# A change to a kernel

A Trainium2 kernel in raw Bass. Each change is traced through the code before it is run; then its result is given, and at the end why.

## The inputs

The reference program's inputs, by name, type and shape:

~~~text
x: float32 [32, 128, 128]
ctx_1024: float32 [32, 128, 128]
mask_BxS2_ff0: float32 [32, 128]
g_xattn: float32 [1]
g_ffn: float32 [1]
L0_xattn_wq: float32 [128, 128]
L0_xattn_bq: float32 [128]
L0_xattn_wk: float32 [128, 128]
L0_xattn_bk: float32 [128]
L0_xattn_wv: float32 [128, 128]
L0_xattn_bv: float32 [128]
L0_xattn_wo: float32 [128, 128]
L0_xattn_bo: float32 [128]
L0_ffn_gate_w: float32 [128, 8]
L0_ffn_w1: float32 [8, 128, 512]
L0_ffn_w3: float32 [8, 128, 512]
L0_ffn_w2: float32 [8, 512, 128]
~~~

## The kernel

This version passes the check below. Parts that the changes do not touch are left out, as marked.

~~~python
from contextlib import ExitStack
import numpy as np
import concourse.bass as bass
from concourse import mybir
P = 128
F32 = mybir.dt.float32
BF16 = mybir.dt.bfloat16
I32 = mybir.dt.int32
U32 = mybir.dt.uint32
ALU = mybir.AluOpType
ACT = mybir.ActivationFunctionType
AX = mybir.AxisListType
H = 16
WINDOW, GLOBAL = 32, 16
MASKED = -1e36
EPS = 1e-5
PARTS = 3
def build(nc, x, ctx_in, mask_in, g_xattn, g_ffn, wq, bq, wk, bk, wv, bv, wo, bo, gate_w, w1, w3, w2, out):
    B, S, D = x.shape
    E, _, F = w1.shape
    assert S == P and D == P
    DK = D // H
    T = B * S
    GB = 4
    NG = B // GB
    GT = GB * S
    FC = F // P
    SCALE = float(1.0 / np.sqrt(DK))
    QUART = S // 4
# ... lines 30 to 32 left out
    ROWS_K = WIN_AT[0] + ROWS_W + PARTS * DK
    ROWS_M = WIN_AT[1] + ROWS_W + PARTS * DK
    ROWS_X = ROWS_M + PARTS
    assert WINDOW == QUART and 2 * GLOBAL == QUART and ROWS_K + PARTS <= WIN_AT[1] and ROWS_X <= P
    PRODUCTS = tuple((i, 2 * PARTS - 1 - j) for n in range(PARTS, 0, -1) for i, j in zip(range(n), reversed(range(n))))
    HB = GB
    QW = P // HB
    NB = H // HB
# ... lines 41 to 50 stand in the diff
    YRING = 4
    mask_d = nc.dram_tensor("mask_parts_scratch", (PARTS, T), BF16, kind="Internal").ap()
    rows_d = nc.dram_tensor("expert_rows_scratch", (E * CAP + E * P, XW), F32, kind="Internal").ap()
    z_d = nc.dram_tensor("sums_scratch", (T + 2 * E * P, D), F32, kind="Internal").ap()
    with ExitStack() as stack:
        def sb(name, shape, dt=F32):
            return stack.enter_context(nc.sbuf_tensor(name, shape, dt))
        def sem(name):
            return stack.enter_context(nc.semaphore(name))
        ps1 = stack.enter_context(nc.psum_tensor("ps_max_scores", [P, 2, 512], F32))
        ps2 = stack.enter_context(nc.psum_tensor("ps_scores", [P, NB, 512], F32))
        psm = stack.enter_context(nc.psum_tensor("ps_values", [P, 512], F32))
        psy = stack.enter_context(nc.psum_tensor("ps_out", [P, 512], F32))
        early = ExitStack()
        def sb_early(name, shape, dt=F32):
            return early.enter_context(nc.sbuf_tensor(name, shape, dt))
        stats = sb_early("stats", [P, B, 6])
        mv = sb_early("mv", [P, B, 2])
        rstd = sb_early("rstd", [P, B])
        std_x = sb_early("std_x", [P, B])
        shift = sb_early("shift", [P, B])
        cg = sb_early("cg", [P, 2, GB, D])
        xn = sb_early("xn", [P, 2, GB, D])
        xnT = sb_early("xnT", [P, 2, GT])
        ctxT = sb_early("ctxT", [P, 2, GT])
# ... lines 76 to 85 stand in the diff
        stays = sb("stays", [P, NT])
        behind = sb("behind", [P, NT], I32)
        tile_r = sb("tile_r", [P, NT], I32)
        assert E == NG and 2 * PARTS * GT * 2 == (2 * F + FC * D) * 4
        EW = 2 * F + FC * D
        w_sb_all = sb("w_all", [P, E, EW])
        parts = w_sb_all[:].bitcast(BF16).rearrange("p g (n t) -> p g n t", t=GT)
        ident = sb("ident", [P, P])
# ... lines 94 to 102 left out
        iota_t = sb("iota_t", [P, NT])
# ... lines 104 to 106 left out
        minus_half = sb("minus_half", [P, GB])
        xs_all = sb("xs", [P, B, XE])
        xs = xs_all[:, :, 0:D]
# ... lines 110 to 112 left out
        gate_c = sb("gate_c", [P, E + 1])
# ... lines 114 to 122 left out
        tg = sb("tg", [P, 2])
        mrow = sb("mrow", [B, S])
        mres = sb("mres", [B, S])
        mpart = sb("mpart", [B, PARTS, S], BF16)
        va = sb("va", [P, B, H, VW])
        qs = [sb(f"qs{u}", [P, H, GT], BF16) for u in range(2)]
        ks = [sb(f"ks{u}", [P, H, GT], BF16) for u in range(2)]
        pT = sb("pT", [P, H, S])
        rsplit = sb("rsplit", [P, 2, P // H, H])
        upper = rsplit[:].bitcast(BF16).rearrange("p u a (h w) -> p u a h w", w=2)
# ... lines 133 to 139 stand in the diff
        by_dim_ready = sem("by_dim_ready")
        small_loaded = sem("small_loaded")
# ... lines 142 to 175 left out
        mean_ready = sem("mean_ready")
        router_loaded = sem("router_loaded")
        router_turned = sem("router_turned")
        router_ready = sem("router_ready")
# ... lines 180 to 213 left out
        def project_sync(sp):
            x_v = x.rearrange("b s d -> s b d")
            def load_x(i):
                n = B // XCH
                sp.dma_start(xs[:, i * n:(i + 1) * n], x_v[:, i * n:(i + 1) * n]).then_inc(x_loaded[i], 16)
# ... lines 219 to 249 left out
        def window_rows(pool):
            half = QUART - GLOBAL
# ... lines 252 to 272 left out
            pool.affine_select(out=span, in_=span, compare_op=ALU.is_ge, fill=0.0, base=0,
                               pattern=[[0, half]], channel_multiplier=-1).then_inc(win_ready, 1)
# ... lines 275 to 279 left out
        def project_gpsimd(pool):
            pool.memset(ident[:], 0.0).then_inc(pool_step, 1)
            pool.memset(ident_b[:], 0.0).then_inc(pool_step, 1)
            pool.wait_ge(pool_step, 2)
            for m in (ident, ident_b):
                pool.affine_select(out=m[:], in_=m[:], compare_op=ALU.not_equal, fill=1.0, base=0,
# ... lines 286 to 292 stand in the diff
                                   w_sb[n][:].rearrange("p (h d) -> p d h", d=DK), scale, 0.0, ALU.mult, ALU.add)\
                    .then_inc(by_dim_ready, 1)
            pool.memset(va[:, :, :, DK:VW], 1.0)
# ... lines 296 to 324 left out
                               pattern=[[0, HB], [-1, 2 * QUART]], channel_multiplier=1).then_inc(pool_step, 1)
            pool.wait_ge(pool_step, 7)
# ... lines 327 to 333 stand in the diff
                    pool.memset(vst[:], 0.0).then_inc(vst_zeroed, 1)
                last_part(g)
            return last_part
        def project_scalar(act):
            for n, src in (("q", wq), ("k", wk), ("v", wv)):
                act.dma_start(w_sb[n][:], src).then_inc(proj_loaded, 16)
            act.dma_start(bq_col[:], bq.rearrange("(h d a) -> d h a", d=DK, a=1), allow_slow_non_contiguous=True)\
# ... lines 341 to 348 left out
            act.dma_start(wo_x[:, 0:D], wo).then_inc(router_loaded, 16)
            act.dma_start(bo_x[:, 0:D], bo.partition_broadcast(P)).then_inc(router_loaded, 16)
# ... lines 351 to 358 left out
            def copy_turned(g, u):
                act.wait_ge(ctx_turned, g + 1)
                nc.scalar.copy(ctxT[:, u], ps2[:, 1]).then_inc(turned_copied, 1)
                act.wait_ge(xn_turned, g + 1)
                nc.scalar.copy(xnT[:, u], ps2[:, 0]).then_inc(turned_copied, 1)
            def first_part(g, u):
                act.wait_ge(qk_done, g + 1)
                for s, b in enumerate((bqs_col, bk_col)):
                    ins = nc.scalar.activation(parts[:, g, (0, 2 * PARTS - 1)[s]], ps_qk(g, u)[:, s], ACT.Identity,
                                               bias=b[:, 0:1])
                ins.then_inc(qk_copied, 1)
            def normalise(g, u):
# ... lines 371 to 373 left out
                for j in range(GB):
                    b = g * GB + j
                    nc.scalar.activation(xn[:, u, j], xs[:, b], ACT.Identity, bias=shift[:, b:b + 1],
                                         scale=rstd[:, b:b + 1]).then_inc(xn_written, 1)
            normalise(0, 0)
            normalise(1, 1)
            std(1)
# ... lines 381 to 387 stand in the diff
            first_part(0, 0)
            act.wait_ge(mpart_ready, 1)
            act.dma_start(mask_d.rearrange("a (b s) -> b a s", s=S), mpart[:]).then_inc(mpart_stored, 16)
# ... lines 391 to 399 left out
            nc.scalar.activation(tg[:], gates[:], ACT.Tanh).then_inc(gates_ready, 1)
# ... lines 401 to 406 left out
        def project_vector(dve):
            def statistics(i):
                n = B // XCH
                dve.wait_ge(x_loaded[i], 16)
                for b in range(i * n, (i + 1) * n):
                    nc.vector.bn_stats(stats[:, b], xs[:, b]).then_inc(var_stats, 1)
# ... lines 413 to 416 left out
                nc.vector.tensor_scalar(mv[:, i * n:(i + 1) * n, 1], mv[:, i * n:(i + 1) * n, 1], EPS, None,
                                        ALU.add).then_inc(var_ready, 1)
            def invert(i):
# ... lines 420 to 423 left out
                nc.vector.scalar_tensor_tensor(out=shift[:, i * n:(i + 1) * n], in0=mv[:, i * n:(i + 1) * n, 0],
                                               scalar=-1.0, in1=rstd[:, i * n:(i + 1) * n],
                                               op0=ALU.mult, op1=ALU.mult).then_inc(shift_ready, 1)
            def fix(side):
                to = (qs, ks)[side][0][0:ROWS_X].rearrange("p h (b s) -> p (h b) s", s=S)
                nc.vector.tensor_copy(to, fixed[0:ROWS_X, side].unsqueeze(1).to_broadcast([ROWS_X, H * GB, S]))\
                    .then_inc(fixed_ready, 1)
# ... lines 431 to 437 stand in the diff
                dve.wait_ge(v_done, g + 1)
                nc.vector.tensor_tensor(
                    va[:, g * GB:(g + 1) * GB, :, 0:DK].rearrange("p b h d -> p (b h) d"),
                    psm[:].rearrange("p (c d) -> p c d", d=DK),
                    bv_row[:].unsqueeze(1).to_broadcast([P, GB, D]).rearrange("p b (h d) -> p b h d", h=H),
                    ALU.add).then_inc(v_copied, 1)
            def split(g, u):
# ... lines 445 to 448 left out
                for s, b in enumerate((bqs_col, bk_col)):
                    ins = nc.vector.scalar_tensor_tensor(
                        out=qkf[:, u, s], in0=ps_qk(g, u)[:, s], scalar=b[:, 0:1],
                        in1=parts[:, g, (0, 2 * PARTS - 1)[s]], op0=ALU.add, op1=ALU.subtract)
                ins.then_inc(split1, 1)
# ... lines 454 to 475 left out
        def project_tensor(pe):
            def turn(g, u, between=None):
# ... lines 478 to 480 left out
                for j in range(GB):
                    ins = nc.tensor.transpose(ps2[:, 1, j * P:(j + 1) * P], ctx_at(g)[:, j], ident[:])
                ins.then_inc(ctx_turned, 1)
# ... lines 484 to 486 left out
                for j in range(GB):
                    ins = nc.tensor.transpose(ps2[:, 0, j * P:(j + 1) * P], xn[:, u, j], ident[:])
                ins.then_inc(xn_turned, 1)
            def project(g, u):
# ... lines 491 to 498 left out
                for j in range(GB):
                    ins = nc.tensor.matmul(psm[:, j * P:(j + 1) * P], ctxT[:, u, j * P:(j + 1) * P],
                                           w_sb["v"][:], start=True, stop=True)
                ins.then_inc(v_done, 1)
            def turn_router():
                pe.wait_ge(router_loaded, 16 * ROUTER)
                pe.wait_ge(mean_ready, 2)
                nc.tensor.matmul(psy[:, 0:E], ident[:], gate_sb[:], start=True, stop=False)
                nc.tensor.matmul(psy[:, 0:E], minus_mean[:], gate_sb[:], start=False, stop=True)
                nc.tensor.transpose(psy[:, P:2 * P], wo_x[:, 0:D], ident[:])
                nc.tensor.transpose(psy[:, 2 * P:3 * P], bo_x[:, 0:D], ident[:]).then_inc(router_turned, 1)
            def project_gates(g, u):
                pe.wait_ge(router_ready, 2)
# ... lines 512 to 518 stand in the diff
            turn(0, 0, turn_router)
            turn(1, 1)
            pe.wait_ge(proj_loaded, 16 * PROJ)
            pe.wait_ge(by_dim_ready, 2)
            for g in range(NG - 2):
                project(g, g % 2)
                project_gates(g, g % 2)
                turn(g + 2, g % 2)
# ... lines 527 to 542 stand in the diff
        top_e = sb("top_e", [P, GB, 8], U32)
        ed = sb("ed", [P, GB])
        ed1 = sb("ed1", [P, GB])
        new_oh = sb("new_oh", [P, E])
        posf = sb("posf", [P, 2, GB])
        pos = sb("pos", [P, 2, 2, GB], U32)
# ... lines 549 to 566 left out
        out_done = sem("out_done")
        res_done = sem("res_done")
        wait_passed = [sem(f"wait_passed{e}") for e in range(2)]
# ... lines 570 to 577 stand in the diff
        odds_ready = sem("odds_ready")
        oh_ready = sem("oh_ready")
# ... lines 580 to 582 left out
        gates_written = sem("gates_written")
        pos_ready = sem("pos_ready")
        rows_ready = sem("rows_ready")
        scattered = [sem(f"scattered{u}") for u in range(2)]
        AHEAD = 3
        UNROLL = 2 * GB
# ... lines 589 to 595 left out
        class At:
            def __init__(self, it, c):
                self.it, self.c = it, c
                self.b = it * UNROLL + c
                self.g = it * (UNROLL // GB) + c // GB
                self.j = c % GB
                self.u = (c // GB) % 2
                self.half = it * (UNROLL // 2) + c // 2
                self.turn = it * (UNROLL // GB // 2) + c // GB // 2
                self.known = isinstance(it, int)
            def plus(self, n):
                return At(self.it, self.c + n)
            def exists(self):
                return not self.known or 0 <= self.b < B
            def is_past(self, n):
                return not self.known or self.b >= n
        def batches(eng, step):
            for c in range(UNROLL):
                step(At(0, c))
            with eng.Fori(1, 1 + LOOPS) as it:
                for c in range(UNROLL):
# ... lines 617 to 622 stand in the diff
                self.u = (at.c // GB - less) % 2
                self.half = at.it * (UNROLL // GB // 2) + (at.c // GB - less) // 2
                self.known = at.known
            def exists(self):
                return not self.known or 0 <= self.g < NG
            def is_past(self, n):
                return not self.known or self.g >= n
        def route(at, phase):
            g = Group(at, 1)
            return g if at.j == phase and g.exists() else None
        def stand_alone(eng):
            eng.sem_inc(wait_passed[eng is nc.gpsimd], 1)
        AFTER = At(B // UNROLL - 1, UNROLL)
        LAST = Group(AFTER, 1)
# ... lines 637 to 640 left out
        def begin_sums(sp, groups, n):
            sp.wait_ge(res_done, groups.stop * GB)
# ... lines 643 to 680 left out
        def attend_tensor(pe, project_group, project_gates):
# ... lines 682 to 685 left out
            def score_max(at, banks=range(NB)):
                col = at.j * S
                if at.j % 2 == 0 and 0 in banks:
                    pe.wait_ge(qk_loaded[at.u][at.j // 2], at.turn * (16 * LOADS) + 16 * LOADS)
# ... lines 690 to 698 left out
            def turn_max(at):
# ... lines 700 to 706 left out
                if at.is_past(4):
                    pe.wait_ge(res_done, at.b - 3)
                elif at.known and at.b == 0:
                    pe.wait_ge(router_ready, 4)
                nc.tensor.transpose(ps_np, rsplit[:, at.c % 2].rearrange("p a h -> p (a h)"), ident[:])\
                    .then_inc(npart_turned, 1)
            def score(at):
                col = at.j * S
                pe.wait_ge(nmax_loaded[at.c % 2], at.half * 16 + 16)
# ... lines 716 to 724 left out
            def values(at, half):
# ... lines 726 to 729 left out
                pe.wait_ge(exp_done, at.b * 2 + (half + 1))
                for second in range(2):
                    for j in range(HB):
                        i = half * HB + j
                        ins = nc.tensor.matmul(psm[j * QW:(j + 1) * QW, half * P:(half + 1) * P],
                                               vst[:, at.c % 2, i, second * QW:(second + 1) * QW],
                                               pT[:, 2 * i + second], start=(second == 0), stop=(second == 1))
                if half == 1:
                    ins.then_inc(pv_done, 1)
            def turn_values(at):
                pe.wait_ge(oT_ready, at.b + 1)
                for n in range(2):
                    ins = nc.tensor.transpose(psm[:, n * P:(n + 1) * P], oT[:, n * P:(n + 1) * P], ident[:])
                ins.then_inc(o_turned, 1)
            def turn_attn(at):
                pe.wait_ge(attn_ready, at.b + 1)
                if at.is_past(1):
                    pe.wait_ge(res_done, at.b)
                if at.plus(3).exists():
                    pe.wait_ge(npT_ready, at.b + 4)
                nc.tensor.transpose(ps_aT, attn[:].rearrange("p h d -> p (h d)"), ident[:]).then_inc(attn_turned, 1)
            def project(at, before=None):
# ... lines 752 to 754 left out
                nc.tensor.matmul(ps_y, attnT[:], wo_x[:], start=True, stop=True).then_inc(out_done, 1)
# ... lines 756 to 776 left out
            def late(t):
                if t == 5:
                    pe.wait_ge(rank_taken, NG - 1)
                    pe.wait_ge(res_done, B)
# ... lines 781 to 784 left out
            def step(at):
                last, ahead = at.plus(-1), at.plus(AHEAD)
                if at.exists():
                    score(at)
                if at.is_past(1) and last.exists():
                    turn_values(last)
                if ahead.exists():
                    score_max(ahead, range(0, 2))
                if at.plus(2).exists():
                    turn_max(at.plus(2))
                if at.exists():
                    values(at, 0)
                if ahead.exists():
                    score_max(ahead, range(2, 3))
                if at.is_past(1) and last.exists():
                    turn_attn(last)
                if at.exists():
                    values(at, 1)
                if ahead.exists():
                    score_max(ahead, range(3, 4))
                if at.is_past(1) and last.exists():
                    if (r := route(at, 2)):
                        project(last, lambda: ranks(r))
                    elif at.known and at.b == COUNTED:
                        project(last, lambda: count(EARLY))
                    else:
                        project(last)
# ... lines 812 to 829 left out
        def attend_scalar(act, first_part):
            def copy_max(at):
                act.wait_ge(npart_turned, at.b + 1)
                if at.is_past(2):
                    act.wait_ge(nmax_loaded[at.c % 2], at.half * 16)
                nc.scalar.copy(npT[:, at.c % 2], ps_np_upper[0:PARTS * H]).then_inc(npT_ready, 1)
# ... lines 836 to 839 left out
            def exps(at, n):
                act.wait_ge(scored, at.b * NB + (n + 1) * (NB // 2))
                if at.is_past(1):
# ... lines 843 to 846 left out
            def copy_values(at):
                act.wait_ge(pv_done, at.b + 1)
                nc.scalar.copy(oT[:], psm[:, 0:2 * P]).then_inc(oT_ready, 1)
# ... lines 850 to 868 stand in the diff
                nc.scalar.activation(ed[:], ed[:], ACT.Exp).then_inc(odds_ready, 1)
            def step(at):
                last, ahead = at.plus(-1), at.plus(AHEAD)
                if at.is_past(1) and last.exists():
                    copy_values(last)
                if at.exists():
                    exps(at, 0)
                    exps(at, 1)
                if (r := route(at, 3)):
                    odds(r)
                if at.plus(2).exists():
                    copy_max(at.plus(2))
# ... lines 881 to 891 stand in the diff
                if part == 0:
                    copy_values(AFTER.plus(-1))
                    square(AFTER.plus(-2))
                else:
                    copy_attn(AFTER.plus(-1))
# ... lines 897 to 906 stand in the diff
            first_part(NG - 1, 1)
            act.wait_ge(router_turned, 2)
            nc.scalar.copy(wo_x[:, D:XE], psy[:, 0:E + 1]).then_inc(router_ready, 1)
            nc.scalar.copy(bo_x[:, D:XE], psy[:, P:P + E + 1]).then_inc(router_ready, 1)
            for c in range(2):
                copy_max(At(0, c))
                load_max(At(0, c))
            batches(act, step)
            return after, late
        def attend_vector(dve, bias_v, split, take_gates):
# ... lines 917 to 924 left out
            def residual(at):
# ... lines 926 to 928 left out
                nc.vector.scalar_tensor_tensor(out=xs_all[:, at.b], in0=ps_y, scalar=tg[:, 0:1], in1=xs_all[:, at.b],
                                               op0=ALU.mult, op1=ALU.add).then_inc(res_done, 1)
# ... lines 931 to 942 left out
            def normalise(at):
                dve.wait_ge(o_turned, at.b + 1)
                nc.vector.reciprocal(rden[:], ps_on[:, :, DK]).then_inc(rden_ready, 1)
                dve.wait_ge(rden_ready, at.b + 1)
                nc.vector.tensor_tensor(attn[:], ps_on[:, :, 0:DK], rden[:].unsqueeze(2).to_broadcast([P, H, DK]),
                                        ALU.mult).then_inc(attn_ready, 1)
            gbe = [P, GB, E]
            kgbe = [P, 2, GB, E]
# ... lines 951 to 957 stand in the diff
                        nc.vector.max(top[:, j], lg[:, j]).then_inc(choice_step, 1)
                elif part == 1:
                    dve.wait_ge(choice_step, before + GB + 1)
                    if r.is_past(1):
                        dve.wait_ge(gates_written, r.g * 2)
                    stand_alone(dve)
                    for j in range(GB):
                        nc.vector.max_index(top_e[:, j], top[:, j], lg[:, j]).then_inc(choice_step, 1)
                    nc.vector.tensor_tensor(ed[:], top[:, :, 1], top[:, :, 0], ALU.subtract).then_inc(choice_step, 1)
                else:
                    dve.wait_ge(choice_step, before + 2 * GB + 2)
                    nc.vector.tensor_tensor(oh[:], iota_e[:].unsqueeze(1).unsqueeze(1).to_broadcast(kgbe),
                                            top_e[:, :, 0:2].rearrange("p b k -> p k b").unsqueeze(3).to_broadcast(kgbe),
                                            ALU.is_equal).then_inc(choice_step, 1)
# ... lines 972 to 979 stand in the diff
                                        cap_e[:].unsqueeze(1).to_broadcast(gbe), ALU.add).then_inc(rank_taken, 1)
                dve.wait_ge(rank_taken, r.g + 1)
            def places(r, part):
                if part == 0:
                    nc.vector.tensor_tensor(tmp[:], oh[:], rank[:].unsqueeze(1).to_broadcast(kgbe), ALU.mult)
                    nc.vector.tensor_reduce(new_oh[:], ohb[:].rearrange("p b e -> p e b"), AX.X, ALU.add)\
                        .then_inc(place_step, 1)
                elif part == 1:
                    dve.wait_ge(place_step, r.g * 4 + 1)
                    nc.vector.tensor_reduce(posf[:], tmp[:], AX.X, ALU.add).then_inc(place_step, 1)
                    nc.vector.tensor_tensor(oh_sum[:], oh_sum[:], new_oh[:], ALU.add).then_inc(oh_summed, 1)
                else:
                    dve.wait_ge(odds_ready, r.g + 1)
                    nc.vector.tensor_scalar(ed1[:], ed[:], 1.0, None, ALU.add).then_inc(place_step, 1)
                    dve.wait_ge(place_step, r.g * 4 + 3)
                    nc.vector.reciprocal(ed1[:], ed1[:]).then_inc(place_step, 1)
            def step(at):
                last, ahead = at.plus(-1), at.plus(AHEAD)
                out = last if at.is_past(1) and last.exists() else None
                chosen, placed = route(at, 1), route(at, 3)
                if out:
                    normalise(out)
                if at.known and at.b == B - 1:
                    for loaded in w_loaded:
                        dve.wait_ge(loaded, 16 * 3 * E // WEIGHTS)
                    dve.wait_ge(scored, (B - GB) * NB)
                    for t in range(2):
                        copy_weights(dve, t, t)
                for part, banks in enumerate((range(0, 1), range(1, 3), range(3, NB))):
                    if ahead.exists():
                        take_max(ahead, banks)
                    if part == 2:
                        split_max(ahead if ahead.exists() else None, out)
                        if (r := route(at, 2)):
                            take_ranks(r)
                            scale_gap(r)
                        if at.known and at.b == COUNTED:
                            dve.wait_ge(counted, 1)
                            nc.vector.tensor_copy(cnt[:], ps_l[:, 0:E]).then_inc(count_taken, 1)
                    if chosen:
                        choose(chosen, part)
                    if placed:
                        places(placed, part)
                if at.known and at.b in PLANNING:
                    plan_sure(dve, PLANNING.index(at.b))
            def after(part):
                if part == 0:
                    normalise(AFTER.plus(-1))
# ... lines 1028 to 1035 stand in the diff
                elif t == 8:
                    for part in range(3):
                        places(LAST, part)
                elif t >= 10:
# ... lines 1040 to 1055 left out
        def attend_gpsimd(pool, last_part):
            def add_bias(g):
                rows = xs_all[:, bass.ds(g * GB, GB)]
                pool.tensor_tensor(rows, rows, bo_x[:].unsqueeze(1).to_broadcast([P, GB, XE]), ALU.add)\
                    .then_inc(bias_added, 1)
            def copy_v(at):
                if at.is_past(2):
                    pool.wait_ge(pv_done, at.b - 1)
                stand_alone(pool)
                pool.tensor_copy(vst[:, at.c % 2].rearrange("p i (s w) -> p (i s) w", w=VS)[:, :, 0:VW],
                                 va[:, at.b]).then_inc(vst_ready, 1)
# ... lines 1067 to 1080 stand in the diff
                pool.wait_ge(rows_ready, r.g * 2 + 2)
# ... lines 1082 to 1106 stand in the diff
                pool.wait_ge(pool_step, 10)
                pool.iota(fill[:].bitcast(U32)[:, :, X_IDX], [[P, 2 * E]], base=T, channel_multiplier=1)\
                    .then_inc(fill_ready, 1)
            def step(at):
                sent = Group(at, 2)
                if at.plus(1).exists():
                    copy_v(at.plus(1))
                if at.known and at.b + 1 < NG:
                    add_bias(at.b + 1)
                if (r := route(at, 2)):
                    route_std(r)
                    route_tokens(r)
                if at.known and at.b == 2:
                    padding_rows()
# ... lines 1121 to 1130 stand in the diff
            copy_v(At(0, 0))
            pool.wait_ge(gates_ready, 2)
            pool.wait_ge(router_ready, 4)
            pool.tensor_scalar(bo_x[:], bo_x[:], tg[:, 0:1], 0.0, ALU.mult, ALU.add).then_inc(pool_step, 1)
            pool.wait_ge(pool_step, 9)
            add_bias(0)
            def late(t):
                n = t - (LATE - 2 * GB)
                if t < GB:
                    scatter(Group(AFTER, 2), (GB + t,))
                if n >= 0:
                    if n == 0:
                        place_rows(LAST)
                    scatter(LAST, (n,))
            def after():
                place_rows(Group(AFTER, 2))
# ... lines 1147 to 1153 stand in the diff
        cnt_i = sb("cnt_i", [P, E], I32)
        nt_s = sb("nt_s", [P, E], I32)
        nt_f = sb("nt_f", [P, E])
        runs = sb("runs", [P, 2 * E])
        run_end = sb("run_end", [P, 2 * E])
# ... lines 1159 to 1167 stand in the diff
        planned = sem("planned")
        end_ready = sem("end_ready")
        tail_stored = sem("tail_stored")
        plan_steps = [0]
        def plan_then(dve, ins):
            plan_steps[0] += 1
            ins.then_inc(plan_step, 1)
# ... lines 1175 to 1186 left out
        def place_tiles(dve, lo, hi, n, part):
            shape = [P, hi - lo, n]
            is_past, by = (t[:, 0:(hi - lo) * n].rearrange("p (t n) -> p t n", n=n) for t in (past, past_by))
# ... lines 1190 to 1213 left out
        def plan_sure(dve, part):
# ... lines 1215 to 1223 left out
            else:
                dve.wait_ge(scored, (B - GB) * NB)
# ... lines 1226 to 1240 left out
        def plan_sync(sp):
            sp.wait_ge(end_ready, 1)
            for e in range(E):
                row = sp.value_load(end_i[0:1, e:e + 1], min_val=e * CAP, max_val=e * CAP + T)
                sp.dma_start(rows_d[bass.ds(row, P)], fill[:, e]).then_inc(tail_stored, 16)
# ... lines 1246 to 1248 left out
            for u in range(2):
                sp.wait_ge(scattered[u], NG // 2 * (2 * GB * 16))
        xg_u = xg[:].bitcast(U32)
        w13 = qs[0][:].bitcast(F32).rearrange("p h t -> p (h t)")[:, 0:2 * 2 * F]\
            .rearrange("p (u n f) -> p u n f", u=2, n=2)
# ... lines 1254 to 1259 stand in the diff
        up_done = sem("up_done")
        w13_ready = sem("w13_ready")
# ... lines 1262 to 1265 left out
        sent = [sem(f"sent{u}") for u in range(YRING)]
        out_stored = sem("out_stored")
        ps_a, ps_b = (ps2[:, 0], ps2[:, 2]), (ps2[:, 1], ps2[:, 3])
        def ps_x(t):
            return ps1[:, 0, P:2 * P] if isinstance(t, int) and t < 2 else psm[:, 0:P]
# ... lines 1271 to 1289 left out
        def experts_sync(sp):
            def load(t, u, turn):
                row = sp.value_load(tile_r[0:1, bass.ds(t, 1)], min_val=0, max_val=E * CAP + (E - 1) * P)
                if not (isinstance(t, int) and t < RING):
                    sp.wait_ge(sent[u % YRING], sent_before(u, turn - 1) * 16 + 16)
                sp.dma_start(xg[:, u], rows_d[bass.ds(row, P)]).then_inc(xg_loaded[u], 16)
            sp.wait_ge(planned, 1)
            for u in range(2):
                sp.wait_ge(scattered[u], len(range(u, EARLY, 2)) * (2 * GB * 16))
# ... lines 1299 to 1307 left out
        def copy_out(eng, half):
            rows = out.rearrange("b s d -> (b s) d")
            at = slice(half * (T // 2), (half + 1) * (T // 2))
            eng.dma_start(rows[at].rearrange("(p r) d -> p (r d)", p=P), z_d[at].rearrange("(p r) d -> p (r d)", p=P))\
                .then_inc(out_stored, 16)
        def wait_sent(eng):
            for u in range(YRING):
# ... lines 1315 to 1322 stand in the diff
                for n, (bank, done) in enumerate(((ps_a, gate_done), (ps_b, up_done))):
                    for c in range(FC):
                        ins = nc.tensor.matmul(bank[u % 2][:, c * P:(c + 1) * P], w13[:, u % 2, n, c * P:(c + 1) * P],
                                               xgT[:], start=True, stop=True)
                    ins.then_inc(done, 1)
            def down(t, u, at):
                pe.wait_ge(hid_ready, t + 1)
                pe.wait_ge(yt_ready, t + 1)
                for c in range(FC):
                    ins = nc.tensor.matmul(ps_d, hidT[:, u % 2, c * P:(c + 1) * P],
                                           w_sb_all[:].rearrange("p e f -> p (e f)")[:, bass.ds(at + 2 * F + c * D, D)],
                                           start=(c == 0), stop=(c == FC - 1))
                ins.then_inc(down_done, 1)
            def step(t, u, turn):
                before = expert(pe, t - 1)
                up(t, u)
                c = u + 1
                turn_rows(t + 1, c % RING, turn + c // RING)
                down(t - 1, u - 1, before)
# ... lines 1342 to 1344 left out
            pe.wait_ge(exp_done, 2 * B)
# ... lines 1346 to 1363 left out
        def experts_scalar(act, after, late):
            def copy_rows(t):
                act.wait_ge(xg_turned, t + 1)
                nc.scalar.copy(xgT[:], ps_x(t)).then_inc(xgT_ready, 1)
            def gate(t, u):
                act.wait_ge(gate_done, t + 1)
                nc.scalar.activation(act_s[:, u % 2], ps_a[u % 2], ACT.Silu).then_inc(silu_done, 1)
            def scale_out(t, u, turn):
                act.wait_ge(down_done, t + 1)
                if not (isinstance(t, int) and t < YRING):
                    act.wait_ge(sent[u % YRING], sent_before(u, turn) * 16)
                nc.scalar.activation(yt[:, u % YRING], ps_d, ACT.Copy, scale=xg[:, u, X_GATE:X_GATE + 1])\
                    .then_inc(yt_ready, 1)
            def step(t, u, turn):
                gate(t, u)
                if not (isinstance(t, int) and t == NT - 1):
                    copy_rows(t + 1)
                if not (isinstance(t, int) and t == 0):
                    scale_out(t - 1, (u - 1) % RING, turn + (u - 1) // RING)
# ... lines 1383 to 1393 left out
            step(NT - 1, (NT - 1) % RING, (NT - 1) // RING)
            scale_out(NT - 1, (NT - 1) % RING, (NT - 1) // RING)
            wait_sent(act)
            copy_out(act, 1)
        def experts_vector(dve, after, late):
            def gated(t, u, turn):
                dve.wait_ge(silu_done, t + 1)
# ... lines 1401 to 1412 stand in the diff
                step(t, t % RING, t // RING)
                late(t)
            tiles(dve, step, LATE, NT - 2)
            for t in range(NT - 2, NT):
                gated(t, t % RING, 0)
        def experts_gpsimd(pool, after, late):
            def send(t, u, turn):
                if not (isinstance(t, int) and t == 0):
                    extra = pool.value_load(behind[0:1, t:t + 1] if isinstance(t, int) else
                                            behind[0:1, bass.ds(t, 1)], min_val=0, max_val=16)
                    for d in range(1, YRING):
                        if not (isinstance(t, int) and t < d):
                            before = turn * (RING // YRING) + (u - d) // YRING
                            pool.wait_ge(sent[(u - d) % YRING],
# ... lines 1427 to 1429 left out
                pool.indirect_dma_start(
                    out=z_d, out_offset=bass.IndirectOffsetOnAxis(ap=xg_u[:, u, X_IDX:X_IDX + 1], axis=0),
                    in_=yt[:, u % YRING], in_offset=None, compute_op=ALU.add).then_inc(sent[u % YRING], 16)
# ... lines 1433 to 1485 left out
~~~

## The check

Each version is built for the chip and then run in the instruction-level simulator with its race detector on. The run must end, and the outputs must be finite and agree with the reference within bounds. A version can fail by a data race, a semaphore race, a deadlock, NaN or inf, wrong values, a read of memory that it has not written, or a refusal by the build. The simulator fills memory that was never written with NaN and refuses most reads of bytes that still belong to an earlier tile.

## Change 1, to the kernel above

~~~diff
--- before.py
+++ after.py
@@ -41,10 +41,11 @@
     VW = DK + 1
     NT = 2 * T // P + E - 1
     CAP = T + P
-    XW = D + 2
-    X_IDX, X_GATE = D, D + 1
-    XE = D + E + 1
-    X_MEAN = XE - 1
+    XE = D + 1 + E
+    X_MEAN = D
+    LOGITS = slice(D + 1, D + 1 + E)
+    X_IDX, X_GATE, X_STD = D + 1, D + 2, D + 3
+    XW = D + 4
     EARLY = NG - 3
     SURE = -((E * (P - 1) - 2 * EARLY * GT) // P)
     RING = 12
@@ -76,10 +77,16 @@
         qkf = sb_early("qkf", [P, 2, 2, GT])
         early.close()
         fill = sb("fill", [P, 2 * E, XW])
-        xr = sb("xr", [P, 2, 2, GB, XW])
         xg = sb("xg", [P, RING, XW])
         yt = sb("yt", [P, YRING, D])
+        xh = sb("xh", [P, 2, D])
         xgT = sb("xgT", [P, P])
+        squares = sb("squares", [P, D])
+        tmp = sb("tmp", [P, 2, GB, E])
+        oh = sb("oh", [P, 2, GB, E])
+        attn = sb("attn", [P, H, DK])
+        attnT = sb("attnT", [P, S])
+        past, past_by = (sb(name, [P, max(SURE * E, (NT - SURE) * 2 * E)]) for name in ("past", "past_by"))
         tile_f = sb("tile_f", [P, NT])
         tile_ef = sb("tile_ef", [P, NT])
         tile_e = sb("tile_e", [P, NT], I32)
@@ -133,7 +140,7 @@
         oh_sum = sb("oh_sum", [P, E], BF16)
         VS = QW + QW // 2
         vst = sb("vst", [P, 2, H // 2, 2 * VS])
-        idx_f = sb("idx_f", [P, 2, GB])
+        idx_f = sb("idx_f", [P, GB])
         XCH = 4
         x_loaded = [sem(f"x_loaded{i}") for i in range(XCH)]
         proj_loaded = sem("proj_loaded")
@@ -286,7 +293,7 @@
                                    pattern=[[-1, P]], channel_multiplier=1).then_inc(ident_ready, 1)
             window_rows(pool)
             pool.memset(minus_mean[:], -1.0 / D).then_inc(mean_ready, 1)
-            pool.memset(gate_c[:, E:E + 1], -1.0 / D).then_inc(mean_ready, 1)
+            pool.memset(gate_c[:, 0:1], -1.0 / D).then_inc(mean_ready, 1)
             pool.wait_ge(proj_loaded, 16 * PROJ)
             for n, scale in (("q", SCALE), ("k", 1.0)):
                 pool.tensor_scalar(w_by_dim[n][:].rearrange("p (d h) -> p d h", h=H),
@@ -327,7 +334,7 @@
             pool.affine_select(out=wmask[:], in_=wmask[:], compare_op=ALU.is_ge, fill=0.0, base=-GLOBAL,
                                pattern=[[0, HB], [0, 2 * QUART]], channel_multiplier=1).then_inc(pool_step, 1)
             for t, pattern, base, mult in ((iota_e, [[1, E]], 0, 0), (cap_e, [[CAP, E]], 0, 0),
-                                           (iota_t, [[1, NT]], 0, 0), (idx_f, [[0, 2], [S, GB]], 0, 1)):
+                                           (iota_t, [[1, NT]], 0, 0), (idx_f, [[S, GB]], 0, 1)):
                 pool.iota(t[:], pattern, base=base, channel_multiplier=mult, allow_small_or_imprecise_dtypes=True)
             for g in range(NG - 2):
                 if g == 1:
@@ -381,7 +388,7 @@
             act.wait_ge(gates_ready, 1)
             copy_turned(0, 0)
             act.wait_ge(router_turned, 1)
-            nc.scalar.copy(gate_c[:, 0:E], psy[:, 0:E]).then_inc(router_ready, 1)
+            nc.scalar.copy(gate_c[:, 1:E + 1], psy[:, 0:E]).then_inc(router_ready, 1)
             nc.scalar.copy(oT[:], psy[:, P:3 * P]).then_inc(router_ready, 1)
             copy_turned(1, 1)
             normalise(2, 0)
@@ -431,7 +438,7 @@
             def take_gates(g):
                 dve.wait_ge(gates_done, g + 1)
                 nc.vector.tensor_tensor(
-                    xs_all[:, g * GB:(g + 1) * GB, D:D + E], psy[:, 0:GB * E].rearrange("p (b e) -> p b e", e=E),
+                    xs_all[:, g * GB:(g + 1) * GB, LOGITS], psy[:, 0:GB * E].rearrange("p (b e) -> p b e", e=E),
                     std_x[:, g * GB:(g + 1) * GB].unsqueeze(2).to_broadcast([P, GB, E]), ALU.mult)\
                     .then_inc(gates_taken, 1)
             def bias_v(g):
@@ -512,7 +519,7 @@
                 if not (isinstance(g, int) and g == 0):
                     pe.wait_ge(gates_taken, g)
                 for j in range(GB):
-                    ins = nc.tensor.matmul(psy[:, j * E:(j + 1) * E], xnT[:, u, j * P:(j + 1) * P], gate_c[:, 0:E],
+                    ins = nc.tensor.matmul(psy[:, j * E:(j + 1) * E], xnT[:, u, j * P:(j + 1) * P], gate_c[:, 1:E + 1],
                                            start=True, stop=True)
                 ins.then_inc(gates_done, 1)
             pe.wait_ge(ident_ready, 2)
@@ -527,16 +534,11 @@
             return project, project_gates
         npT = sb("npT", [PARTS * H, 2, S], BF16)
         rden = sb("rden", [P, H])
-        attn = sb("attn", [P, H, DK])
-        attnT = sb("attnT", [P, S])
-        squares = sb("squares", [P, D])
         var2 = sb("var2", [P, 2, GB])
-        rstd2 = sb("rstd2", [P, GB])
-        shift2 = sb("shift2", [P, GB])
-        xr_u = xr[:].bitcast(U32)
+        var_eps = sb("var_eps", [P, GB])
+        gate2 = sb("gate2", [P, 2, GB])
+        xs_u = xs_all[:].bitcast(U32)
         lg = sb("lg", [P, GB, E])
-        tmp = sb("tmp", [P, 2, GB, E])
-        oh = sb("oh", [P, 2, GB, E])
         ohb = sb("ohb", [P, GB, E], BF16)
         rank = sb("rank", [P, GB, E])
         top = sb("top", [P, GB, 8])
@@ -570,8 +572,7 @@
         squared = sem("squared")
         sum_begun = [sem(f"sum_begun{n}") for n in range(2)]
         r_pool = sem("r_pool")
-        xr_ready = sem("xr_ready")
-        xr_copied = sem("xr_copied")
+        second_ready = sem("second_ready")
         choice_step = sem("choice_step")
         place_step = sem("place_step")
         gap_ready = sem("gap_ready")
@@ -617,6 +618,9 @@
                     step(At(it, c))
             for c in range(UNROLL):
                 step(At(B // UNROLL - 1, c))
+        def each_batch(step):
+            for b in range(B):
+                step(At(b // UNROLL, b % UNROLL))
         class Group:
             def __init__(self, at, less):
                 self.g = at.g - less
@@ -850,19 +854,11 @@
             def copy_attn(at):
                 act.wait_ge(attn_turned, at.b + 1)
                 nc.scalar.copy(attnT[:], ps_aT).then_inc(attnT_ready, 1)
-            def norm_rows(r, half):
-                act.wait_ge(r_pool, r.g * 3 + 3)
-                for j in range(half * (GB // 2), (half + 1) * (GB // 2)):
-                    nc.scalar.activation(xr[:, r.u, 0, j, 0:D], xs[:, r.g * GB + j], ACT.Identity,
-                                         bias=shift2[:, j:j + 1], scale=rstd2[:, j:j + 1]).then_inc(xr_ready, 1)
-            def copy_choice(r):
-                act.wait_ge(xr_ready, (r.g + 1) * GB)
-                nc.scalar.copy(xr[:, r.u, 1, :, 0:D], xr[:, r.u, 0, :, 0:D]).then_inc(xr_copied, 1)
             def square(at):
                 if at.is_past(1):
                     act.wait_ge(squared, at.b)
                 act.wait_ge(res_done, at.b + 1)
-                nc.scalar.activation(squares[:], xs[:, at.b], ACT.Square, bias=xs_all[:, at.b, X_MEAN:XE],
+                nc.scalar.activation(squares[:], xs[:, at.b], ACT.Square, bias=xs_all[:, at.b, X_MEAN:X_MEAN + 1],
                                      accum_out=var2[:, at.u, at.j:at.j + 1]).then_inc(squared, 1)
             def odds(r):
                 act.wait_ge(gap_ready, r.g + 1)
@@ -881,11 +877,6 @@
                     load_max(at.plus(2))
                 if at.is_past(1) and last.exists():
                     copy_attn(last)
-                if (r := route(at, 2)):
-                    norm_rows(r, 0)
-                if (r := route(at, 3)):
-                    norm_rows(r, 1)
-                    copy_choice(r)
                 if at.is_past(2):
                     square(at.plus(-2))
             def after(part):
@@ -897,10 +888,6 @@
             def late(t):
                 if t == 1:
                     square(AFTER.plus(-1))
-                elif t in (3, 4):
-                    norm_rows(LAST, t - 3)
-                elif t == 5:
-                    copy_choice(LAST)
                 elif t == 7:
                     odds(LAST)
             first_part(NG - 2, 0)
@@ -951,7 +938,7 @@
             def choose(r, part):
                 before = r.g * (2 * GB + 3)
                 if part == 0:
-                    nc.vector.tensor_copy(lg[:], xs_all[:, bass.ds(r.g * GB, GB), D:D + E]).then_inc(choice_step, 1)
+                    nc.vector.tensor_copy(lg[:], xs_all[:, bass.ds(r.g * GB, GB), LOGITS]).then_inc(choice_step, 1)
                     dve.wait_ge(choice_step, before + 1)
                     stand_alone(dve)
                     for j in range(GB):
@@ -972,8 +959,9 @@
                     dve.wait_ge(choice_step, before + 2 * GB + 3)
                     nc.vector.tensor_tensor(ohb[:], oh[:, 0], oh[:, 1], ALU.add).then_inc(oh_ready, 1)
             def scale_gap(r):
-                dve.wait_ge(r_pool, r.g * 3 + 2)
-                nc.vector.tensor_tensor(ed[:], ed[:], rstd2[:], ALU.mult).then_inc(gap_ready, 1)
+                dve.wait_ge(r_pool, r.g * 2 + 2)
+                nc.vector.tensor_tensor(ed[:], ed[:], xs_all[:, bass.ds(r.g * GB, GB), X_STD], ALU.mult)\
+                    .then_inc(gap_ready, 1)
             def take_ranks(r):
                 dve.wait_ge(ranked, r.g + 1)
                 nc.vector.tensor_tensor(rank[:], ps_l.rearrange("p (b e) -> p b e", e=E),
@@ -1028,8 +1016,8 @@
                 else:
                     residual(AFTER.plus(-1))
             def late(t):
-                if 2 <= t <= 4:
-                    choose(LAST, t - 2)
+                if t <= 2:
+                    choose(LAST, t)
                 elif t == 6:
                     take_ranks(LAST)
                     scale_gap(LAST)
@@ -1067,14 +1055,14 @@
             def route_std(r):
                 pool.wait_ge(squared, (r.g + 1) * GB)
                 stand_alone(pool)
-                pool.tensor_scalar(rstd2[:], var2[:, r.u], 1.0 / D, EPS, ALU.mult, ALU.add).then_inc(r_pool, 1)
-                pool.wait_ge(r_pool, r.g * 3 + 1)
-                pool.tensor_tensor(rstd2[:], rstd2[:], minus_half[:], ALU.pow).then_inc(r_pool, 1)
-                pool.wait_ge(r_pool, r.g * 3 + 2)
-                pool.tensor_tensor(shift2[:], xs_all[:, bass.ds(r.g * GB, GB), X_MEAN], rstd2[:], ALU.mult)\
+                pool.tensor_scalar(var_eps[:], var2[:, r.u], 1.0 / D, EPS, ALU.mult, ALU.add).then_inc(r_pool, 1)
+                pool.wait_ge(choice_step, r.g * (2 * GB + 3) + 1)
+                pool.wait_ge(r_pool, r.g * 2 + 1)
+                stand_alone(pool)
+                pool.tensor_tensor(xs_all[:, bass.ds(r.g * GB, GB), X_STD], var_eps[:], minus_half[:], ALU.pow)\
                     .then_inc(r_pool, 1)
             def route_tokens(r):
-                pool.tensor_copy(xr_u[:, r.u, :, :, X_IDX], idx_f[:]).then_inc(rows_ready, 1)
+                pool.tensor_copy(xs_u[:, bass.ds(r.g * GB, GB), X_IDX], idx_f[:]).then_inc(rows_ready, 1)
                 pool.wait_ge(rows_ready, r.g * 2 + 1)
                 stand_alone(pool)
                 pool.tensor_scalar(idx_f[:], idx_f[:], float(GT), 0.0, ALU.add, ALU.add).then_inc(rows_ready, 1)
@@ -1082,25 +1070,34 @@
                 stand_alone(pool)
             def place_rows(r):
                 pool.wait_ge(place_step, r.g * 4 + 4)
+                if r.is_past(2):
+                    pool.wait_ge(scattered[r.u], r.half * (2 * GB * 16))
                 stand_alone(pool)
                 pool.tensor_copy(pos[:, r.u], posf[:]).then_inc(pos_ready, 1)
-                pool.tensor_scalar(xr[:, r.u, 0, :, X_GATE], ed1[:], tg[:, 1:2], 0.0, ALU.mult, ALU.add)\
-                    .then_inc(gates_written, 1)
+                gate = xs_all[:, bass.ds(r.g * GB, GB), X_GATE]
+                pool.tensor_scalar(gate, ed1[:], tg[:, 1:2], 0.0, ALU.mult, ALU.add).then_inc(gates_written, 1)
                 pool.wait_ge(gates_written, r.g * 2 + 1)
                 stand_alone(pool)
-                pool.tensor_tensor(xr[:, r.u, 1, :, X_GATE], xr[:, r.u, 0, :, X_GATE], ed[:], ALU.mult)\
-                    .then_inc(gates_written, 1)
+                pool.tensor_tensor(gate2[:, r.u], gate, ed[:], ALU.mult).then_inc(gates_written, 1)
+            def second_gates(r):
+                pool.wait_ge(scattered[r.u], r.half * (2 * GB * 16) + GB * 16)
+                stand_alone(pool)
+                pool.tensor_copy(xs_all[:, bass.ds(r.g * GB, GB), X_GATE], gate2[:, r.u]).then_inc(second_ready, 1)
             def scatter(r, rows):
                 if 0 in rows:
                     pool.wait_ge(pos_ready, r.g + 1)
                     pool.wait_ge(gates_written, r.g * 2 + 2)
-                    pool.wait_ge(xr_copied, r.g + 1)
+                    pool.wait_ge(rows_ready, r.g * 2 + 1)
+                    stand_alone(pool)
+                if GB in rows:
+                    second_gates(r)
+                    pool.wait_ge(second_ready, r.g + 1)
                     stand_alone(pool)
                 for n in rows:
-                    j, k = n // 2, n % 2
+                    k, j = n // GB, n % GB
                     pool.indirect_dma_start(
                         out=rows_d, out_offset=bass.IndirectOffsetOnAxis(ap=pos[:, r.u, k, j:j + 1], axis=0),
-                        in_=xr[:, r.u, k, j], in_offset=None).then_inc(scattered[r.u], 16)
+                        in_=xs_all[:, r.g * GB + j, 0:XW], in_offset=None).then_inc(scattered[r.u], 16)
             def padding_rows():
                 pool.wait_ge(v_copied, NG)
                 pool.memset(fill[:], 0.0).then_inc(pool_step, 1)
@@ -1121,10 +1118,7 @@
                 if sent.exists():
                     if at.j == 0:
                         place_rows(sent)
-                    scatter(sent, (range(0, 2), range(2, 5), range(5, 7), range(7, 8))[at.j])
-                if at.j == 3 and sent.exists() and (not at.known or sent.g + 2 < NG):
-                    pool.wait_ge(scattered[sent.u], sent.half * (2 * GB * 16) + 2 * GB * 16)
-                    stand_alone(pool)
+                    scatter(sent, (range(0, 2), range(2, 4), range(4, 6), range(6, 8))[at.j])
             for g in range(NG - 2, NG):
                 last_part(g)
             pool.wait_ge(vst_zeroed, 1)
@@ -1147,7 +1141,7 @@
                 scatter(Group(AFTER, 2), range(GB))
                 route_std(LAST)
                 route_tokens(LAST)
-            batches(pool, step)
+            each_batch(step)
             return after, late
         cnt = sb("cnt", [P, E])
         cnt_f = sb("cnt_f", [P, E])
@@ -1159,9 +1153,7 @@
         jump = sb("jump", [P, 2 * E])
         end_f = sb("end_f", [P, E])
         end_i = sb("end_i", [P, E], I32)
-        past, past_by = (ks[0][:].bitcast(F32).rearrange("p h t -> p (h t)")[:, i * GT * H // 4:(i + 1) * GT * H // 4]
-                         for i in range(2))
-        assert SURE < NT and (NT - SURE) * 2 * E <= GT * H // 4
+        assert SURE < NT
         plan_step = sem("plan_step")
         counted = sem("counted")
         count_taken = sem("count_taken")
@@ -1254,6 +1246,7 @@
         act_s, hidT = (qs[1][:].bitcast(F32).rearrange("p h t -> p (h t)")[:, i * 2 * F:(i + 1) * 2 * F]
                        .rearrange("p (u f) -> p u f", u=2) for i in range(2))
         xg_loaded = [sem(f"xg_loaded{u}") for u in range(RING)]
+        xh_ready = sem("xh_ready")
         xg_turned = sem("xg_turned")
         xgT_ready = sem("xgT_ready")
         gate_done = sem("gate_done")
@@ -1315,8 +1308,8 @@
                 eng.wait_ge(sent[u], 16 * len(range(u, NT, YRING)))
         def experts_tensor(pe, after, late):
             def turn_rows(t, u, turn):
-                pe.wait_ge(xg_loaded[u], turn * 16 + 16)
-                nc.tensor.transpose(ps_x(t), xg[:, u, 0:D], ident[:]).then_inc(xg_turned, 1)
+                pe.wait_ge(xh_ready, t + 1)
+                nc.tensor.transpose(ps_x(t), xh[:, u % 2], ident[:]).then_inc(xg_turned, 1)
             def up(t, u):
                 pe.wait_ge(xgT_ready, t + 1)
                 pe.wait_ge(w13_ready, t + 1)
@@ -1401,12 +1394,23 @@
                 dve.wait_ge(up_done, t + 1)
                 nc.vector.tensor_tensor(hidT[:, u % 2], act_s[:, u % 2], ps_b[u % 2],
                                         ALU.mult).then_inc(hid_ready, 1)
+            def norm_rows(t, u, turn):
+                dve.wait_ge(xg_loaded[u], turn * 16 + 16)
+                if not (isinstance(t, int) and t < 2):
+                    dve.wait_ge(xg_turned, t - 1)
+                nc.vector.tensor_scalar(xh[:, u % 2], xg[:, u, 0:D], xg[:, u, X_MEAN:X_MEAN + 1],
+                                        xg[:, u, X_STD:X_STD + 1], ALU.add, ALU.mult).then_inc(xh_ready, 1)
             def step(t, u, turn):
                 gated(t, u, turn)
                 copy_weights(dve, t + 2, u)
+                c = u + 2
+                norm_rows(t + 2, c % RING, turn + c // RING)
+            for t in range(2):
+                norm_rows(t, t, 0)
             after(0)
             gated(0, 0, 0)
             copy_weights(dve, 2, 0)
+            norm_rows(2, 2, 0)
             after(1)
             late(0)
             for t in range(1, LATE):
~~~

### Trace

1. Hunks in order.
- Column layout: X_MEAN = D, LOGITS = D+1..D+E, X_IDX, X_GATE and X_STD at D+1, D+2, D+3, XW = D+4.
- `xr` goes; `xh` comes; `squares`, `tmp`, `oh`, `attn`, `attnT`, `past` and `past_by` move behind `early.close()`.
- `idx_f` becomes [P, GB], its iota too. The mean column of `gate_c` becomes column 0, the gates 1..E; `take_gates` and `project_gates` follow.
- New `var_eps`, `gate2`, `xs_u`, `second_ready`, `each_batch`. `norm_rows` and `copy_choice` leave ScalarE.
- `r_pool` now counts 2 per group. DVE `late` runs `choose` at t = 0..2, formerly 2..4.
- Pool writes X_STD, X_IDX and X_GATE into `xs_all` and scatters from it, k outer and j inner; the wait that ended each group goes.
- `past` leaves `ks[0]`. PE turns `xh`; DVE gains `norm_rows` with `xh_ready`.

2. Sizes. `2*PARTS*GT*2 == (2*F+FC*D)*4` gives F = 512. E == NG, so E is a multiple set by B; with B = 32, E = 8. XW = D+4 = 132 and XE = D+9 = 137, so `xs_all[:, b, 0:XW]` lies inside its row. X_IDX..X_STD lie on the first three logits.

3. Are logits overwritten before they are read? `pool.wait_ge(choice_step, r.g * (2 * GB + 3) + 1)` precedes the pow that writes X_STD. Each group adds 1+4+4+1+1 = 11, and the first is the `lg` copy, so group 0 needs 1 and group 7 needs 78. X_IDX and X_GATE follow on Pool after that wait. The order holds.

4. Does the row hold what its consumer expects? X_MEAN is the negated mean (`-1.0 / D`), X_STD is (var+eps)^-0.5, and `norm_rows` computes (x + mean) * std, equal to the former scale and shift. Fill rows are zero in those columns and give 0. Both pointer scalars of that tensor_scalar are fp32, so they have the same dtype, as the Trainium skill asks of two [P, 1] scalars in one instruction.

5. `var2` on two halves: `norm_rows` on ScalarE used to wait for `r_pool`. What now keeps square(group g+2) behind route_std(g)? ScalarE runs `odds(g)` at phase 3 of group g+1, waiting `gap_ready`, which DVE gives after `r_pool >= 2g+2`. Square for g+2 comes later on the same queue. That chain also covers `var_eps`.

6. Scatter. Group 0: place_rows, rows 0,1 | 2,3 | 4,5 | 6,7 at j = 0..3. Row 4 triggers `second_gates`, waiting `scattered[0] >= 64`; only four DMAs of that semaphore were issued by then, so 64 means all landed, and X_GATE may be rewritten. Group 2 waits `scattered[0] >= 128` before `pos[:, 0]` and `gate2[:, 0]` are rewritten; group 6 waits 384. Since every user of a semaphore waits for the previous total, SP's 3*128 and 2*128 cannot be filled by later groups. X_STD reaches the DMA through `gap_ready`, `odds_ready` and `place_step`.

7. Overlay. The early buffers end near 26 KB with `qkf` at about 17.8 KB; `squares` and `attn` lie over it. Can `attn` be written while `last_part` still uses `qkf`? normalise(0) waits `o_turned`, which follows `pv_done`, then `vst_ready` of `copy_v(At(0, 0))`, issued on Pool after both `last_part` calls. `squares` follows `res_done`, later still. `xr` (8,320 bytes) freed roughly pays for `past` and the rest.

8. Tile pipeline. norm_rows(2) waits `xg_turned >= 1` and reuses xh[0]; norm_rows(3) waits 2; norm_rows(70) (NT = 71) waits 69, issued in step 68. RING = 12 is even, so u % 2 equals t % 2. PE's `xh_ready >= t+1` matches one increment per tile.

9. Can DVE hang at norm_rows(0), now ahead of `after(0)`? Loads wait `planned` and the scatters of groups 0..4, which Pool issues by batch 27. Formerly gated(0) already stood before residual(B-1), so tile 0's load did not need `res_done == B`. Where SP calls `begin_sums`, and the lines after its scatter waits, are left out; nothing printed shows a cycle.

10. DVE tail. The order is now `norm_rows(2, 2, 0)`, `after(1)`, `late(0)`. `after(1)` is `residual(AFTER.plus(-1))`, a scalar_tensor_tensor with `out=xs_all[:, at.b]` for b = 31, all 137 columns, signalled by `res_done`. `late(0)` is now `choose(LAST, 0)`, whose first instruction is `tensor_copy(lg[:], xs_all[:, bass.ds(28, 4), LOGITS])`. It reads batch 31's columns 129..136, the tail of the row just written. Is there a wait between? Part 0 has only `before = ...` ahead of the copy, and its wait on `choice_step` comes after.

11. Could something else order that pair? In the body, residual of a group's last batch runs at j = 0 and the `lg` copy at j = 1 after `normalise`, with `dve.wait_ge(rden_ready, ...)` on a later DVE instruction between. Formerly, at t = 2, gated(2) waited `silu_done >= 3`; ScalarE's gate(2) follows `late(1)`, whose square waits `res_done >= 32`. At t = 0 neither exists: gated(0) and norm_rows(2) precede the residual. The lines of `residual` after its instruction are left out; `res_done` is seen waited on by PE, ScalarE and SP, and no printed DVE line waits on it.

12. Does queue order suffice? The Trainium skill's VectorE page says the DRAIN does not make a same-engine read-after-write safe: a copy of the tail of a tile the previous op just wrote was measured stale without a semaphore. The kernel itself puts waits between such pairs, as with `choice_step` after `lg`, `rden_ready` after the reciprocal and `rank_taken` after `rank`.

13. Remaining place: `each_batch` makes Pool's indices plain integers; `add_bias` and `padding_rows` still fire once each, at b = 0..6 and b = 2.

14. Weighing: everything but the tail closes on a printed line. The residual of batch 31 and the `lg` copy of the last group are adjacent DVE instructions on the same bytes of `xs_all`, with no printed wait. The forecast is that the race detector reports this read-after-write, unless a hidden line at the end of `residual` waits on `res_done`.

Verdict before the run: it fails with a data race (chance of passing: 33 in 100).

### Result

The version failed with a data race.

~~~text
RaceCondition: Single-core race (core 0)
READ(xs) without proper synchronization with prior op WRITE(xs) which is DVE instruction #576, but this READ is only synchronized with DVE instructions through #575.
Prior Instruction I-7798 : DVE TensorScalarPtr wait:S[out_done]>=32 out=[dt.float32@xs_set+4247:[[4384, 128], [1, 137]]] in=[dt.float32@ps_out_set+128:[[512, 128], [1, 137]], dt.float32@tg_set:[[2, 128], [1, 1]], dt.float32@xs_set+4247:[[4384, 128], [1, 137]]] op0=AluOpType.mult reverse0=False op1=AluOpType.add reverse1=False apply_transpose=False is_tensor_scalar_addr=False is_scalar_tensor_tensor=True is_tensor_tensor_scan=False negate_second_output=False  update:S[res_done]++1
Current Instruction I-7799 : DVE TensorCopy out=[dt.float32@lg_set:[[32, 128], [1, 32]]] in=[dt.float32@xs_set+3965:[[4384, 128], [137, 4], [1, 8]]]  update:S[choice_step]++1
~~~

## Trying a fix

Steps 10 to 12 found this: DVE #576 is the residual of batch 31, which raises `res_done`; the unsynchronised READ(xs) is the `lg` copy from `choose(LAST, 0)`. The repair supplies `res_done >= B` before that copy, in `late` at t = 0, where the move removed the ordering.

~~~diff
--- before.py
+++ after.py
@@ -1018,4 +1018,6 @@
             def late(t):
                 if t <= 2:
+                    if t == 0:
+                        dve.wait_ge(res_done, B)
                     choose(LAST, t)
                 elif t == 6:
~~~

Each of the B residuals raises `res_done` once, and the last stands just before `late(0)` on the same queue, so the wait is reachable and puts the copy after the write. It adds no storage and no cycle. The `choice_step` counts stay. The remaining risk is a second fault that the first one hid, in the late scatters or in the buffers moved behind `early.close()`. Chance of passing: 76 in 100.

The patched version passed the check.

The run confirms that the wait closes the reported pair and that no other fault stops the check; the patched version was not run on a chip. It cures the fault: the copy now starts only after the last residual has completed. It keeps the earlier `choose`. The wait could also stand in `choose`, before the `lg` copy.

## Why change 1 failed

The rule comes from the message and from the Trainium skill's VectorE page: issue order on that engine does not make a read-after-write safe. Before the change the copy ran at t = 2, behind `silu_done`. That ScalarE's `late(1)` precedes `gate(2)` is inferred, since its tile loop is left out. The page reports stale columns in such a tail copy, so a chip may read stale logits here too (not run).

The trace in hindsight. The forecast was right, and by the right cause: steps 10 and 12 decide the case, and both hold.

The reported offsets confirm B = 32 and E = 8 of step 2: a row of 4384 elements is 32*137, and the copy reads 8 columns for each of 4 batches.

Steps 11 and 14 left a doubt about the left-out end of `residual`. The message settles it: no wait stood between the two instructions. Step 9 left open where `begin_sums` is called; the patched version, with only one wait added, shows no deadlock there in the simulator. Step 14 goes too far in saying that everything but the tail closes on a printed line, since step 9 rests on lines left out.

To carry over. When a change moves a VectorE step earlier in a tail schedule, list the waits that stood between it and the VectorE instruction that writes its input. If no wait at the new place covers that writer or a later VectorE compute instruction (as `rden_ready` does in the body), directly or through another instruction or engine that waited for it, and no explicit drain stands between, queue order does not replace it.
